# A change to a kernel

A Trainium2 kernel in raw Bass. Each change is traced through the code before it is run; then its result is given, and at the end why.

## The inputs

From the reference program:

~~~python
kernel_name = 'mk_seq_preln_d2_jaxref_r8_31c526'
~~~

The reference program's inputs, by name, type and shape:

~~~text
L0_attn_x: float32 [2, 1024, 128]
L0_attn_Wq: float32 [128, 128]
L0_attn_bq: float32 [128]
L0_attn_Wk: float32 [128, 128]
L0_attn_bk: float32 [128]
L0_attn_Wv: float32 [128, 128]
L0_attn_bv: float32 [128]
L0_attn_Wo: float32 [128, 128]
L0_attn_bo: float32 [128]
L0_ffn_w_gate: float32 [352, 128]
L0_ffn_w_up: float32 [352, 128]
L0_ffn_w_down: float32 [128, 352]
L1_attn_log_A: float32 [128, 32]
L1_attn_B_w: float32 [32, 128]
L1_attn_B_b: float32 [32]
L1_attn_C_w: float32 [32, 128]
L1_attn_C_b: float32 [32]
L1_attn_D_skip: float32 [128]
L1_attn_dt_w: float32 [128, 128]
L1_attn_dt_b: float32 [128]
L1_ffn_gate_w: float32 [128, 8]
L1_ffn_w1: float32 [8, 128, 512]
L1_ffn_b1: float32 [8, 512]
L1_ffn_w2: float32 [8, 512, 128]
L1_ffn_b2: float32 [8, 128]
~~~

## The kernel

This version passes the check below. Parts that the changes do not touch are left out, as marked.

~~~python
from contextlib import ExitStack
import numpy as np
import concourse.bass as bass
from concourse import mybir
F32 = mybir.dt.float32
BF16 = mybir.dt.bfloat16
F32R = mybir.dt.float32r
I32 = mybir.dt.int32
ALU = mybir.AluOpType
ACT = mybir.ActivationFunctionType
AX = mybir.AxisListType
P = 128
BATCH = 2
SEQ = 1024
TOKENS = BATCH * SEQ
D = 128
TILES = TOKENS // P
BANK = 512
CHUNKS = TOKENS // BANK
EPS = 1e-5
HEADS = 16
HD = D // HEADS
QUAD = 4
PASSES = BATCH * HEADS // QUAD
QC = QUAD * HD
KT = SEQ // P
PARTS = 3
PROD = PARTS * PARTS * HD
ROWS = 96
ATT_SCALE = 1.0 / float(np.sqrt(np.float32(HD)))
VW = 16
STEPS = 2 * KT
MAX_TILES = 2
SETS = 3
# ... lines 35 to 38 left out
FFN = 352
# ... lines 40 to 42 left out
NSTATE = 32
EXPERTS = 8
# ... lines 45 to 49 left out
def build_kernel(nc, i, out):
    ctx = ExitStack()
    def sb(name, shape, dt=F32):
        return ctx.enter_context(nc.sbuf_tensor(name, shape, dt))
    def sem(name):
        return ctx.enter_context(nc.semaphore(name))
    with ctx:
        ps = ctx.enter_context(nc.psum_tensor("ps", [P, 8, BANK], F32))
        x = sb("x", [P, TILES, D])
        xc = sb("xc", [P, TILES, D])
        sq = sb("sq", [P, TILES, D])
# ... lines 61 to 74 left out
        sel_b = sb("sel_b", [P, NSTATE], BF16)
        wgate = sb("wgate", [P, EXPERTS])
        b1r = sb("b1r", [EXPERTS * HT, P])
        b2 = sb("b2", [EXPERTS, D])
        tri = sb("tri", [P, EXPERTS, EXPERTS])
        ssm_t = sb("ssm_t", [P, 3, D])
        b1t = sb("b1t", [P, (EXPERTS + 2) * HT])
        b1_now = sb("b1_now", [P, 2, HT])
        phase = ExitStack()
        def sb(name, shape, dt=F32):
            return phase.enter_context(nc.sbuf_tensor(name, shape, dt))
        w4 = sb("w4", [P, 4, D])
        perm = sb("perm", [P, 2, P])
        cos = sb("cos", [P, SEQ])
        sin = sb("sin", [P, SEQ])
        rot = sb("rot", [P, 2, 3, BANK])
        rest = sb("rest", [P, 2, BANK])
        parts = sb("parts", [P, CHUNKS, PARTS, BANK], BF16)
# ... lines 93 to 98 stand in the diff
        wt = sb("wt", [P, 6, D])
        bqk = sb("bqk", [P, 2])
        bperm = sb("bperm", [P, 2, 2])
# ... lines 102 to 112 stand in the diff
        fe = sb("fe", [P, 2, QMAX])
        fblk = sb("fblk", [P, 2, 3, QMAX // QB])
        hid = sb("hid", [P, 2, QMAX])
        hid_q = sb("hid_q", [P, 2, QMAX])
        hid_t = sb("hid_t", [P, 3, BANK])
        gu = sb("gu", [P, 2, 2, QMAX])
        phase.close()
        dbx = sb("dbx", [P, RING, SEQ])
        hst = sb("hst", [P, RING, SEQ])
        cbr = sb("cbr", [P, RING, SEQ])
        hc = sb("hc", [P, RING, SEQ])
        ln_u = sb("ln_u", [P, SEQ])
        a_neg = sb("a_neg", [P, NSTATE])
        dt = sb("dt", [P, TOKENS])
        dtx = sb("dtx", [P, TOKENS])
        zt = sb("zt", [P, TOKENS])
        bc32 = sb("bc32", [P, 2, TOKENS])
        bcp = sb("bcp", [P, TOKENS], BF16)
# ... lines 131 to 136 left out
        act_t = sb("act_t", [P, 2, HT, BANK])
        act_h = sb("act_h", [P, 2, HT, BANK], F32R)
        act_l = sb("act_l", [P, 2, HT, BANK], F32R)
        gate = sb("gate", [P, 2, TOKENS])
        term = sb("term", [P, BANK])
# ... lines 142 to 151 left out
        q_dram = nc.dram_tensor("q_dram", (PASSES, 2, PARTS, QC, BANK), BF16, kind="Internal").ap()
        k_dram = nc.dram_tensor("k_dram", (PASSES, 2, PARTS, QC, BANK), BF16, kind="Internal").ap()
        o_dram = nc.dram_tensor("o_dram", (PASSES, P, SEQ), F32, kind="Internal").ap()
        c_dram = nc.dram_tensor("c_dram", (EXPERTS, TOKENS), F32, kind="Internal").ap()
        s_dram = nc.dram_tensor("s_dram", (BATCH, NSTATE, SEQ), F32, kind="Internal").ap()
        r_dram = nc.dram_tensor("r_dram", (BATCH, HEADS, SEQ), F32, kind="Internal").ap()
# ... lines 158 to 162 left out
        s_rstd = sem("s_rstd")
        s_normed = sem("s_normed")
        s_turned = sem("s_turned")
        s_xt = sem("s_xt")
        s_v1 = sem("s_v1")
        s_p1 = sem("s_p1")
        s_wt_ps = sem("s_wt_ps")
        s_wt = sem("s_wt")
        s_proj = sem("s_proj")
        s_rope_read = sem("s_rope_read")
        s_rope = sem("s_rope")
        s_part1 = sem("s_part1")
        s_rest = sem("s_rest")
        s_part2 = sem("s_part2")
        s_part3 = sem("s_part3")
        s_parts_out = [sem(f"s_parts_out{n}") for n in range(CHUNKS)]
        s_v_ps = sem("s_v_ps")
        s_v = sem("s_v")
# ... lines 181 to 186 stand in the diff
        s_nrow = [sem(f"s_nrow{n}") for n in range(2)]
        s_st = sem("s_st")
        s_exp = sem("s_exp")
        s_pv = sem("s_pv")
        s_o = sem("s_o")
        s_o_out = [sem(f"s_o_out{n}") for n in range(2)]
        s_vq = sem("s_vq")
        s_od = [sem(f"s_od{n}") for n in range(2)]
        s_num = sem("s_num")
        s_rden = sem("s_rden")
        s_ready = sem("s_ready")
        s_att = sem("s_att")
        s_y = sem("s_y")
        s_res = sem("s_res")
        s_out = sem("s_out")
        s_wf = sem("s_wf")
        s_wfz = sem("s_wfz")
        s_quant = sem("s_quant")
# ... lines 205 to 232 left out
        s_c_out = [sem(f"s_c_out{n}") for n in range(BATCH)]
# ... lines 234 to 252 left out
        s_mstep = sem("s_mstep")
# ... lines 254 to 274 left out
        def bc(ap2, n):
            return ap2.unsqueeze(2).to_broadcast([ap2.shape[0], ap2.shape[1], n])
        def abar(slot):
            return ps[:, 2 + 2 * (slot % 2):4 + 2 * (slot % 2), :].rearrange("p k t -> p (k t)")
        def norm_dve_a(k, h):
            a, b = h * TILES // 2, (h + 1) * TILES // 2
            dve_step(nc.vector.tensor_reduce(stat[:, 0, a:b], x[:, a:b, :], AX.X, ALU.add))
# ... lines 282 to 286 left out
        def norm_dve_var(k, h):
            a, b = h * TILES // 2, (h + 1) * TILES // 2
            nc.vector.wait_ge(s_squared, 2 * k + h + 1)
            nc.vector.tensor_reduce(stat[:, 2, a:b], sq[:, a:b, :], AX.X, ALU.add).then_inc(s_var, 1)
# ... lines 291 to 300 left out
        def norm_act(k, h):
# ... lines 302 to 308 left out
            nc.scalar.activation(sq[:, a:b, :], xc[:, a:b, :], ACT.Square).then_inc(s_squared, 1)
# ... lines 310 to 317 left out
        def turn_pe(k, g, bank=None):
# ... lines 319 to 322 left out
            for j in range(4):
                mm = nc.tensor.transpose(ps[:, bank, j * P:(j + 1) * P], xc[:, 4 * g + j, :], ident[:])
            mm.then_inc(s_turned, 1)
        def turn_act(k, g, bank=None):
# ... lines 327 to 330 left out
            if k == 3:
                nc.scalar.wait_ge(s_skip, BATCH)
            nc.scalar.activation(xt[:, g * BANK:(g + 1) * BANK], ps[:, bank, :], ACT.Copy).then_inc(s_xt, 1)
# ... lines 334 to 339 left out
        def quant(n, src, dst, ready, free=None, scaled=None, before_last=None):
# ... lines 341 to 344 left out
            if n >= 2:
                nc.vector.wait_ge(s_quant, n - 1)
            dve_step(nc.vector.tensor_reduce(blk[:, 0], blocks(src), AX.X, ALU.max, apply_absolute_value=True))
            dve_step(nc.vector.tensor_scalar(blk[:, 1], blk[:, 0], 1.0 / 6.0, 1e-12, ALU.mult, ALU.max))
            dve_step(nc.vector.reciprocal(blk[:, 2], blk[:, 1]))
            dve_step(nc.vector.scalar_tensor_tensor(blocks(q), blocks(src), BELOW, bc(blk[:, 2], QB), ALU.mult, ALU.mult))
            if scaled:
                scaled()
            dve_step(nc.vector.tensor_scalar(e.bitcast(I32), q.bitcast(I32), EXP_BITS, HALF_BIT,
                                             ALU.bitwise_and, ALU.bitwise_or))
            dve_step(nc.vector.tensor_scalar(e, e, 1.5, 2.0 ** 22, ALU.max, ALU.mult))
            dve_step(nc.vector.tensor_tensor(q, q, e, ALU.add))
            dve_step(nc.vector.tensor_tensor(q, q, e, ALU.subtract))
            if before_last:
                before_last()
            if free:
                nc.vector.wait_ge(*free)
            nc.vector.tensor_tensor(blocks(dst), blocks(q), bc(blk[:, 1], QB), ALU.mult).then_inc(s_quant, 1)
# ... lines 363 to 368 stand in the diff
            for h in range(2):
                sp.dma_start(x[:, 8 * h:8 * h + 8, :], xv[:, 8 * h:8 * h + 8, :]).then_inc(s_x[h], 16)
            sp.dma_start(ident[:], i["ident"]).then_inc(s_const, 16)
            for n, w in enumerate(("Wq", "Wk", "Wv", "Wo")):
                sp.dma_start(w4[:, n, :], i["L0_attn_" + w]).then_inc(s_const, 16)
            sp.dma_start(perm[:], i["perm"].rearrange("n p c -> p n c")).then_inc(s_const, 16)
            for n, b in enumerate(("bq", "bk")):
                sp.dma_start(bqk[:, n:n + 1], i["L0_attn_" + b].rearrange("(p o) -> p o", o=1)).then_inc(s_const, 16)
            sp.dma_start(cos[:], i["cos"]).then_inc(s_const, 16)
            sp.dma_start(sin[:], i["sin"]).then_inc(s_const, 16)
            for b, t in (("bv", bv_all), ("bo", bo_all)):
                sp.dma_start(t[:], i["L0_attn_" + b].rearrange("(o c) -> o c", o=1).to_broadcast([P, D])).then_inc(s_const, 16)
            sp.wait_ge(s_fill, 1)
            for n in range(SETS):
                for k, t in enumerate((qs[n], ks[n])):
                    sp.dma_start(t[PROD:ROWS].rearrange("n f (a h) t -> n (f a) (h t)", h=2), fill[:, k]).then_inc(s_set, 16)
            sp.wait_ge(s_wfz, 1)
            for n, w in enumerate(("gate", "up")):
# ... lines 387 to 392 left out
            sp.dma_start(wdt[:], i["L1_attn_dt_w"]).then_inc(s_w34, 16)
            sp.dma_start(cols[:, 0:1], col("dt_b")).then_inc(s_w34, 16)
            sp.dma_start(cols[:, 3:4], col("D_skip")).then_inc(s_w34, 16)
            for n in range(4):
                rows = slice(NSTATE * n, NSTATE * (n + 1))
                for m, w in enumerate("BC"):
                    sp.dma_start(wbc[rows, m], i[f"L1_attn_{w}_w"]).then_inc(s_w34, 16)
                    sp.dma_start(cols[rows, 1 + m:2 + m], col(w + "_b")).then_inc(s_w34, 16)
            sp.dma_start(log_a[:], i["L1_attn_log_A"]).then_inc(s_w34, 16)
            sp.dma_start(sel[:], i["sel"]).then_inc(s_w34, 16)
            sp.dma_start(wgate[:], i["L1_ffn_gate_w"]).then_inc(s_w34, 16)
            sp.dma_start(b1r[:], i["L1_ffn_b1"].rearrange("e (h p) -> (e h) p", p=P)).then_inc(s_w34, 16)
            sp.dma_start(b2[:], i["L1_ffn_b2"]).then_inc(s_w34, 16)
            sp.dma_start(tri[:], i["tri"]).then_inc(s_w34, 16)
            def store_parts(u):
                c, kind = divmod(u, 2)
                sp.wait_ge(s_part3, u + 1)
                dst = (q_dram, k_dram)[kind]
# ... lines 411 to 416 stand in the diff
                        "o n (d h) t -> (o n d) (h t)", h=QUAD).unsqueeze(1).to_broadcast([PARTS * HD, PARTS, QUAD * BANK])).then_inc(s_qk[p], 16)
                    for a in range(PARTS):
                        sp.dma_start(ks[p][HD * PARTS * a:HD * PARTS * (a + 1), f], k_dram[bass.ds(it, 1), f].rearrange(
                            "o n (d h) t -> d (o n) (h t)", h=QUAD)).then_inc(s_qk[p], 16)
                sp.dma_start(qs[p][PROD:PROD + 2], fill[0:16, 0, 0:BANK]).then_inc(s_qk[p], 16)
            def store_maxima(it, p, half):
                sp.wait_ge(s_nmax, 2 * it + half + 1)
                for z in range(4):
                    sp.dma_start(
                        qs[p][PROD:PROD + 2, half].rearrange("n h (q t) -> n (h q) t", t=P)[:, :, 32 * z:32 * z + 32],
                        nmax_t[32 * z:32 * z + 32, half, :]).then_inc(s_nrow[half], 16)
            def store_out(it, half):
                sp.wait_ge(s_o, 2 * it + half + 2)
                sp.dma_start(o_dram[bass.ds(it, 1), :, half * BANK:(half + 1) * BANK].rearrange("o r t -> (o r) t"),
                             o_sb[:, half, :]).then_inc(s_o_out[half], 16)
            for u in range(CHUNKS):
                store_parts(u)
            for n in range(CHUNKS):
# ... lines 435 to 440 stand in the diff
            for n in range(CHUNKS):
                sp.wait_ge(s_parts_out[n], 16 * QUAD * 2)
            store_maxima(0, 0, 0)
            store_maxima(0, 0, 1)
            def one_pass(it, p, more, again=None):
                if more:
                    store_maxima(it + 1, (p + 1) % SETS, 0)
# ... lines 448 to 453 stand in the diff
                    store_maxima(it + 1, (p + 1) % SETS, 1)
            def load_out(b):
                sp.wait_ge(s_o_out[0], 16 * (4 * b + 4 + 1))
                sp.wait_ge(s_o_out[1], 16 * (4 * b + 4 + 1))
                rows = o_dram[4 * b:4 * b + 4].rearrange("q (h r) t -> (q h) r t", r=32)
                sp.dma_start(den[:, b], rows[:, HD]).then_inc(s_od[b], 16)
                sp.dma_start(num[:, b * SEQ:(b + 1) * SEQ], rows[:, 0:HD]).then_inc(s_num, 16)
                sp.wait_ge(s_rden, b + 1)
                sp.dma_start(r_dram[b].rearrange("h (c t) -> (h c) t", c=P // HEADS), den[:, b]).then_inc(s_od[b], 16)
                sp.wait_ge(s_od[b], 32)
                sp.dma_start(rden[:, b], r_dram[b].unsqueeze(1).to_broadcast([HEADS, HD, SEQ])).then_inc(s_num, 16)
                sp.wait_ge(s_num, 32 * (b + 1))
                sp.sem_inc(s_ready, 1)
            with sp.Fori(0, PASSES // SETS) as r:
                for p in range(SETS):
                    one_pass(SETS * r + p, p, True, (SETS * r + p + SETS) % PASSES)
            load_out(0)
            one_pass(PASSES - 2, 0, True)
            one_pass(PASSES - 1, 1, False)
            load_out(1)
            def load_expert(e, p):
                sp.dma_start(w12[p][:, 0], i["L1_ffn_w1"][bass.ds(e, 1)].rearrange("o c h -> c (o h)")).then_inc(s_w12[p], 16)
                sp.dma_start(w12[p][:, 1].rearrange("p (t c) -> p t c", c=D),
                             i["L1_ffn_w2"][bass.ds(e, 1)].rearrange("o (t p) c -> p (o t) c", p=P)).then_inc(s_w12[p], 16)
            def load_gate(e, p):
                sp.dma_start(gate[:, p], c_dram[bass.ds(e, 1)].to_broadcast([P, TOKENS])).then_inc(s_gate[p], 16)
# ... lines 480 to 482 left out
            def load_c(b, n, slot):
                m = NSTATE * b + n
                if not (isinstance(m, int) and m < RING):
                    sp.wait_ge(s_hc, m - RING + 1)
                sp.dma_start(cbr[:, slot], s_dram[b, bass.ds(n, 1)].to_broadcast([P, SEQ])).then_inc(s_c[slot], 16)
            for b in range(BATCH):
                sp.wait_ge(s_bc, 4 * (b + 1))
                sp.dma_start(s_dram[b], bc32[0:NSTATE, 1, b * SEQ:(b + 1) * SEQ]).then_inc(s_c_out[b], 16)
# ... lines 491 to 495 left out
            for b in range(BATCH):
# ... lines 497 to 515 left out
        def _(pool):
# ... lines 517 to 523 left out
            for n in range(SETS):
# ... lines 525 to 540 left out
            def values(it, p):
                nc.gpsimd.tensor_copy(vq[p][:, :, :, 0:HD], v[:, bass.ds(it, 1)].rearrange(
                    "p o k (h d) -> p (o k) h d", d=HD)).then_inc(s_vq, 1)
            pool.wait_ge(s_v, 4)
            for p in range(SETS):
                values(p, p)
            with pool.Fori(1, PASSES // SETS) as r:
                for p in range(SETS):
                    pool.wait_ge(s_pv, STEPS * (SETS * (r - 1) + p + 1))
                    values(SETS * r + p, p)
            for p in range(PASSES % SETS):
                pool.wait_ge(s_pv, STEPS * (SETS * (PASSES // SETS - 1) + p + 1))
                values(PASSES - PASSES % SETS + p, p)
# ... lines 554 to 557 left out
            def outflow(b, n, slot, turn):
# ... lines 559 to 561 left out
                if not (isinstance(m, int) and m < RING):
                    pool.wait_ge(s_y3, m - RING + 1)
                nc.gpsimd.tensor_tensor(hc[:, slot], hst[:, slot], cbr[:, slot], ALU.mult).then_inc(s_hc, 1)
            for b in range(BATCH):
# ... lines 566 to 571 left out
            def split_weights(e, p):
                pool.wait_ge(s_w12[p], 16 * (e + 2 - p))
                nc.gpsimd.tensor_tensor(w12_h[:, p], w12[p], zero[:].unsqueeze(2).to_broadcast([P, 2, HIDDEN]),
# ... lines 575 to 577 left out
            pool.wait_ge(s_hc, BATCH * NSTATE)
            pool.wait_ge(s_skip, BATCH)
# ... lines 580 to 589 left out
        def _(act):
# ... lines 591 to 601 left out
            for u in range(2 * CHUNKS):
                b = u % 2
                act.wait_ge(s_rope, u + 1)
                if u >= CHUNKS:
                    act.wait_ge(s_parts_out[u % CHUNKS], 16 * QUAD)
# ... lines 607 to 613 left out
            def one_pass(it, first, between={}):
                for s in range(STEPS):
                    if s in between:
                        between[s]()
                    for j in range(4):
                        n = 4 * s + j
                        if j == 0 and s >= 2:
                            act.wait_ge(s_pv, STEPS * it + s - 1)
                        act.wait_ge(s_st, 4 * STEPS * it + n + 1)
                        nc.scalar.activation(prob[:, n % 8], ps[:, 4 + (first + n) % 3], ACT.Exp,
                                             scale=ATT_SCALE).then_inc(s_exp, 1)
                    if s == KT:
                        evacuate(it, 0)
                evacuate(it, 1)
            def evacuate(it, half):
                act.wait_ge(s_pv, STEPS * it + KT * (half + 1))
                act.wait_ge(s_o_out[half], 16 * (it + 1))
                nc.scalar.activation(o_sb[:, half], ps[:, 7], ACT.Copy).then_inc(s_o, 1)
            for half in range(2):
                act.sem_inc(s_o_out[half], 16)
            with act.Fori(0, PASSES // SETS) as r:
                for p in range(SETS):
                    one_pass(SETS * r + p, 4 * STEPS * p)
            one_pass(PASSES - 2, 0)
# ... lines 638 to 642 left out
            def turned_x(g, bank):
                act.wait_ge(s_turned, 4 + g + 1)
                act.wait_ge(s_v_ps, 4)
                nc.scalar.activation(xt[:, g * BANK:(g + 1) * BANK], ps[:, bank, :], ACT.Copy).then_inc(s_xt, 1)
            def turned_hidden(g):
                for j in range(3):
                    rows = min(P, FFN - j * P)
# ... lines 650 to 652 left out
                    nc.scalar.activation(hid_t[0:rows, j], ps[0:rows, 4 + j], ACT.Copy).then_inc(s_ht, 1)
            def evacuated(p):
                g, m = divmod(p, 2)
                w = slice(m * 2 * FFN, (m + 1) * 2 * FFN)
# ... lines 657 to 664 left out
            one_pass(PASSES - 1, 4 * STEPS, {
# ... lines 666 to 687 left out
            def z_projected(c):
                w = slice(c * BANK, (c + 1) * BANK)
                act.wait_ge(s_zps, 3 * c + 1)
                nc.scalar.activation(zt[:, w], ps[:, 3], ACT.Identity, bias=cols[:, 0:1]).then_inc(s_z, 1)
            def softplus_exp(b):
                w = slice(b * SEQ, (b + 1) * SEQ)
# ... lines 694 to 697 left out
            def first_parts(b):
                w = slice(b * SEQ, (b + 1) * SEQ)
                act.wait_ge(s_bc, 4 * (b + 1))
                nc.scalar.activation(bcp[:, w], bc32[:, 0, w], ACT.Copy).then_inc(s_bp, 1)
            def softplus_ln(b):
                w = slice(b * SEQ, (b + 1) * SEQ)
# ... lines 704 to 707 left out
            def second_parts(b):
                w = slice(b * SEQ, (b + 1) * SEQ)
# ... lines 710 to 723 left out
            def factors(b, n, slot):
                m = NSTATE * b + n
                if not (isinstance(m, int) and m < 2):
                    act.wait_ge(s_scan, m - 1)
                nc.scalar.activation(abar(slot), dt[:, b * SEQ:(b + 1) * SEQ], ACT.Exp,
                                     scale=a_neg[:, bass.ds(n, 1)]).then_inc(s_abar, 1)
# ... lines 730 to 732 left out
            for b in range(BATCH):
# ... lines 734 to 742 left out
            def turn_and_round(g):
                turn_act(3, g)
                nc.scalar.activation(xh[:, g * BANK:(g + 1) * BANK], ps[:, g], ACT.Copy).then_inc(s_xh, 1)
# ... lines 746 to 769 left out
            for n in range(2):
                act.wait_ge(s_combt_ps, n + 1)
                nc.scalar.activation(comb_t[:, n * SEQ:(n + 1) * SEQ].rearrange("e (g t) -> e g t", t=BANK), ps[0:EXPERTS, 4:6],
                                     ACT.Copy).then_inc(s_combt, 1)
            for c in range(CHUNKS):
                act.wait_ge(s_b2, c + 1)
                nc.scalar.activation(acc[:, c * BANK:(c + 1) * BANK], ps[:, 4 + c % 2], ACT.Copy).then_inc(s_acc, 1)
# ... lines 777 to 786 left out
        def _(dve):
# ... lines 788 to 797 left out
            for u in range(2 * CHUNKS):
                c, kind = divmod(u, 2)
                b = u % 2
                t0 = (c % 2) * BANK
                dve.wait_ge(s_proj, u + 1)
                if u >= 2:
                    dve.wait_ge(s_rest, u - 1)
                nc.vector.scalar_tensor_tensor(rot[:, b, 0], ps[:, 4 + 2 * b], bperm[:, 0, kind:kind + 1],
                                               cos[:, t0:t0 + BANK], ALU.add, ALU.mult)
                ins = nc.vector.scalar_tensor_tensor(rot[:, b, 1], ps[:, 5 + 2 * b], bperm[:, 1, kind:kind + 1],
                                                     sin[:, t0:t0 + BANK], ALU.add, ALU.mult)
                ins.then_inc(s_rope_read, 1)
                dve.wait_ge(s_rope_read, u + 1)
                nc.vector.tensor_tensor(rot[:, b, 2], rot[:, b, 0], rot[:, b, 1], ALU.add).then_inc(s_rope, 1)
            for g in range(4):
                b, k0 = divmod(4 * g, KT)
                dve.wait_ge(s_v_ps, g + 1)
                for j in range(4):
                    ins = nc.vector.tensor_tensor(v[:, 4 * b:4 * b + 4, k0 + j, :],
                                                  ps[:, g, j * P:(j + 1) * P].rearrange("p (q c) -> p q c", c=QC),
                                                  bv_all[:].rearrange("p (q c) -> p q c", c=QC), ALU.add)
                ins.then_inc(s_v, 1)
# ... lines 820 to 835 stand in the diff
            with dve.Fori(1, PASSES - 1) as it:
                maxima(it)
            def inverse_denominators(b):
                dve.wait_ge(s_od[b], 16)
                nc.vector.reciprocal(den[:, b], den[:, b]).then_inc(s_rden, 1)
            def attention_out(b):
                w = slice(b * SEQ, (b + 1) * SEQ)
                dve.wait_ge(s_ready, b + 1)
                nc.vector.tensor_tensor(num[:, w], num[:, w], rden[:, b], ALU.mult).then_inc(s_att, 1)
                for g in (2 * b, 2 * b + 1):
                    dve_step(nc.vector.tensor_tensor(x[:, 4 * g:4 * g + 4, :], x[:, 4 * g:4 * g + 4, :],
                                                     bo_all[:].unsqueeze(1).to_broadcast([P, 4, D]), ALU.add))
                    dve.wait_ge(s_y, g + 1)
                    nc.vector.tensor_tensor(x[:, 4 * g:4 * g + 4, :], x[:, 4 * g:4 * g + 4, :],
                                            ps[:, 4 * b + g % 2, :].rearrange("p (t c) -> p t c", c=D), ALU.add).then_inc(s_res, 1)
            inverse_denominators(0)
            maxima(PASSES - 1)
            attention_out(0)
            dve.wait_ge(s_res, 2)
            norm_dve_a(1, 0)
            dve.wait_ge(s_qk[SETS - 1], LOADS * (PASSES // SETS + 1))
            quant(0, wf[:], wfq[:], (s_wf, 16 * 5), scaled=lambda: norm_dve_var(1, 0), before_last=lambda: norm_dve_scale(1, 0))
            quant(1, x_half(xc, 0), x_half(sq, 0), (s_normed, 3))
            def hidden(g, **order):
                for m in range(2):
                    p = 2 * g + m
                    w = slice(m * 2 * FFN, (m + 1) * 2 * FFN)
                    dve.wait_ge(s_silu, 2 * p + 2)
                    nc.vector.tensor_tensor(hid[:, g % 2, w], gu[:, g % 2, 0, w], gu[:, g % 2, 1, w],
                                            ALU.mult).then_inc(s_hid, 1)
                quant(HID_PIECE[g], hid[:, g % 2], hid_q[:, g % 2], (s_hid, 2 * g + 2), **order)
            def down(g):
                dve.wait_ge(s_down, g + 1)
                nc.vector.tensor_tensor(x[:, 4 * g:4 * g + 4, :], x[:, 4 * g:4 * g + 4, :],
                                        ps[:, 7].rearrange("p (t c) -> p t c", c=D), ALU.add).then_inc(s_res, 1)
            hidden(0, scaled=lambda: inverse_denominators(1))
            attention_out(1)
            dve.wait_ge(s_res, 4)
            norm_dve_a(1, 1)
            hidden(1, scaled=lambda: norm_dve_var(1, 1), before_last=lambda: norm_dve_scale(1, 1))
            down(0)
            quant(4, x_half(xc, 1), x_half(sq, 1), (s_normed, 4))
# ... lines 878 to 883 left out
            def bc_projected(c):
                w = slice(c * BANK, (c + 1) * BANK)
# ... lines 886 to 888 left out
            def softplus_u(b):
                w = slice(b * SEQ, (b + 1) * SEQ)
# ... lines 891 to 894 left out
            def softplus_lost(b):
                w = slice(b * SEQ, (b + 1) * SEQ)
                dve.wait_ge(s_u, b + 1)
                dve_step(nc.vector.scalar_tensor_tensor(dt[:, w], dtx[:, w], 1.0, dt[:, w], ALU.subtract, ALU.subtract))
            def softplus_dt(b):
                w = slice(b * SEQ, (b + 1) * SEQ)
# ... lines 901 to 903 left out
            def inflow_factor(b):
                w = slice(b * SEQ, (b + 1) * SEQ)
# ... lines 906 to 924 left out
            def inflow(b, n, slot):
                m = NSTATE * b + n
                dve.wait_ge(s_bb, m + 1)
                if not (isinstance(m, int) and m < RING):
                    dve.wait_ge(s_scan, m - RING + 1)
                nc.vector.tensor_tensor(dbx[:, slot].rearrange("p (k t) -> p k t", k=2),
                                        dtx[:, b * SEQ:(b + 1) * SEQ].rearrange("p (k t) -> p k t", k=2),
                                        ps[:, 0:2], ALU.mult).then_inc(s_dbx, 1)
            def scan(b, n, slot):
# ... lines 934 to 936 left out
                if not (isinstance(m, int) and m < RING):
                    dve.wait_ge(s_hc, m - RING + 1)
                nc.vector.tensor_tensor_scan(hst[:, slot], abar(slot), dbx[:, slot], 0.0, ALU.mult, ALU.add).then_inc(s_scan, 1)
            def skip(b):
                w = slice(b * SEQ, (b + 1) * SEQ)
# ... lines 942 to 953 left out
            for b in range(BATCH):
# ... lines 955 to 961 left out
                dve.wait_ge(s_dt, 2 * BATCH)
# ... lines 963 to 966 left out
                for n in range(NSTATE - RING, NSTATE):
                    if NSTATE * b + n + 1 < BATCH * NSTATE:
# ... lines 969 to 972 left out
            skip(BATCH - 1)
            norm_dve_var(3, 0)
            add_scanned(1)
            def lower_x(c):
                w = slice(c * BANK, (c + 1) * BANK)
# ... lines 978 to 984 left out
            def next_bias(e, p):
                nc.vector.tensor_scalar(b1_now[:, p], b1t[:, bass.ds(HT * e, HT)], 1.0, None, ALU.mult).then_inc(s_b1_now, 1)
# ... lines 987 to 1004 left out
            l_e = lg[:].unsqueeze(3).to_broadcast(shape)
            l_j = lg[:].unsqueeze(2).to_broadcast(shape)
            nc.vector.tensor_tensor(gt[:], l_j, l_e, ALU.is_gt)
            dve_step(nc.vector.tensor_tensor(eq[:], l_j, l_e, ALU.is_equal))
            dve_step(nc.vector.tensor_tensor(eq[:], eq[:], tri[:].unsqueeze(1).to_broadcast(shape), ALU.mult))
            dve_step(nc.vector.tensor_tensor(gt[:], gt[:], eq[:], ALU.add))
            dve_step(nc.vector.tensor_reduce(rank[:], gt[:], AX.X, ALU.add))
            nc.vector.tensor_reduce(top[:, 0], lg[:], AX.X, ALU.max)
# ... lines 1013 to 1015 left out
            dve_step(nc.vector.tensor_reduce(top[:, 1], rank[:], AX.X, ALU.add))
# ... lines 1017 to 1026 left out
            def combine(k, u):
                m = UNITS * k + u
                e, c = divmod(u, CHUNKS)
                w = slice(c * BANK, (c + 1) * BANK)
# ... lines 1031 to 1065 left out
        def _(pe):
# ... lines 1067 to 1071 left out
            for n in range(2):
                mm = nc.tensor.matmul(ps[:, 5, 2 * D + 2 * n:2 * D + 2 * n + 2], perm[:, n], bqk[:], start=True, stop=True)
            mm.then_inc(s_wt_ps, 1)
            turn_pe(0, 0)
            turn_pe(0, 1)
            pe.wait_ge(s_wt, 3)
            for u in range(2 * CHUNKS):
                if u == CHUNKS - 1:
                    turn_pe(0, 2)
                    turn_pe(0, 3)
                c, kind = divmod(u, 2)
                pe.wait_ge(s_xt, c + 1)
                if u >= 2:
                    pe.wait_ge(s_rope_read, u - 1)
                for n in range(2):
                    mm = nc.tensor.matmul(ps[:, 4 + 2 * (u % 2) + n], wt[:, 2 * kind + n, :],
                                          xt[:, c * BANK:(c + 1) * BANK], start=True, stop=True)
                mm.then_inc(s_proj, 1)
            for g in range(4):
                pe.wait_ge(s_xt, 4)
                for j in range(4):
                    t = 4 * g + j
# ... lines 1094 to 1108 stand in the diff
                    half, kt = divmod(s, KT)
# ... lines 1110 to 1125 stand in the diff
            def products(it, p, s):
                half, kt = divmod(s, KT)
                if s == 0:
                    pe.wait_ge(s_vq, it + 1)
                if kt == 0:
                    pe.wait_ge(s_o, 2 * it + half + 1)
                pe.wait_ge(s_exp, 4 * STEPS * it + 4 * s + 4)
                for j in range(QUAD):
# ... lines 1134 to 1148 stand in the diff
                    pe.wait_ge(s_exp, 4 * STEPS * PASSES)
                for g in (2 * b, 2 * b + 1):
                    for j in range(4):
                        t = 4 * g + j
                        mm = nc.tensor.matmul(ps[:, 4 * b + g % 2, j * P:(j + 1) * P], num[:, t * P:(t + 1) * P], wt[:, 5, :],
                                              start=True, stop=True)
                    mm.then_inc(s_y, 1)
            def turn_weights():
                pe.wait_ge(s_quant, 1)
                pe.wait_ge(s_res, 2)
                for n in range(2):
                    for j in range(3):
                        rows = min(P, FFN - j * P)
                        nc.tensor.transpose(ps[:, 1 + n, j * P:j * P + rows], wfq[0:rows, (3 * n + j) * D:(3 * n + j + 1) * D],
                                            ident[0:rows, 0:rows])
                for j in range(3):
                    rows = min(P, FFN - j * P)
                    mm = nc.tensor.transpose(ps[0:rows, 3, j * D:(j + 1) * D], wfq[:, 6 * D + j * P:6 * D + j * P + rows], ident[:])
                mm.then_inc(s_wft_ps, 1)
            def turn_x(g, bank):
                for j in range(4):
                    mm = nc.tensor.transpose(ps[:, bank, j * P:(j + 1) * P], sq[:, 4 * g + j, :], ident[:])
                mm.then_inc(s_turned, 1)
            def gate_up(p):
                if p % 4 == 0:
                    pe.wait_ge(s_xt, 4 + p // 2 + 2)
                for n in range(2):
                    if p:
                        pe.wait_ge(s_silu, 2 * p - 1 + n)
                    for t in range(2):
                        mm = nc.tensor.matmul(ps[:, 2 * n + t, 0:FFN], xt[:, (2 * p + t) * P:(2 * p + t + 1) * P],
                                              wgu_t[:, n, :], start=True, stop=True)
                    mm.then_inc(s_gu, 1)
            def turn_hidden(g):
                pe.wait_ge(s_quant, HID_PIECE[g] + 1)
                for j in range(3):
                    rows = min(P, FFN - j * P)
                    if g:
                        pe.wait_ge(s_ht, 3 * g - 3 + j + 1)
                    for t in range(4):
                        mm = nc.tensor.transpose(ps[0:rows, 4 + j, t * P:(t + 1) * P],
                                                 hid_q[:, g % 2, t * FFN + j * P:t * FFN + j * P + rows], ident[:])
                    mm.then_inc(s_ht_ps, 1)
            def down(g):
                pe.wait_ge(s_ht, 3 * g + 3)
                if g:
                    pe.wait_ge(s_res, 4 + g)
                else:
                    pe.wait_ge(s_o, 2 * PASSES + 1)
                for t in range(4):
                    for j in range(3):
                        rows = min(P, FFN - j * P)
                        mm = nc.tensor.matmul(ps[:, 7, t * D:(t + 1) * D], hid_t[0:rows, j, t * P:(t + 1) * P],
                                              wd_t[0:rows, j, :], start=(j == 0), stop=(j == 2))
                mm.then_inc(s_down, 1)
            def turn_first_x():
                pe.wait_ge(s_quant, 2)
# ... lines 1206 to 1212 stand in the diff
            project_out(1)
            pe.wait_ge(s_res, 4)
            turn_hidden(0)
            down(0)
            turn_hidden(1)
            down(1)
            pe.wait_ge(s_quant, X_PIECE[1] + 1)
            turn_x(2, 4)
            turn_x(3, 5)
            for p in range(4, PAIRS):
                gate_up(p)
            pe.wait_ge(s_w34, 16 * N_W34)
            pe.wait_ge(s_silu, 2 * PAIRS)
            nc.tensor.transpose(ps[:, 0, 0:D], wdt[:], ident[:])
            for n in range(2):
                nc.tensor.transpose(ps[:, 0, (n + 1) * D:(n + 2) * D], wbc[:, n], ident[:])
            nc.tensor.transpose(ps[:, 0, 3 * D:3 * D + EXPERTS * HT], b1r[:],
# ... lines 1230 to 1236 left out
            def project(c):
                pe.wait_ge(s_xt, 8 + max(c, 1) + 1)
                for n in range(3):
# ... lines 1240 to 1244 left out
                    nc.tensor.matmul(ps[:, 3 - n], ssm_t[:, n], xt[:, c * BANK:(c + 1) * BANK],
# ... lines 1246 to 1254 left out
            def rows(b, n):
                m = NSTATE * b + n
                pick = sel_b[:, bass.ds(n, 1)].to_broadcast([P, P])
                if not (isinstance(m, int) and m < 1):
                    pe.wait_ge(s_dbx, m)
                for k in range(2):
                    mm = nc.tensor.matmul(ps[:, k], pick, bcp[:, b * SEQ + k * BANK:b * SEQ + (k + 1) * BANK],
                                          start=True, stop=True)
                mm.then_inc(s_bb, 1)
            def total(b, n, slot):
                m = NSTATE * b + n
                first = isinstance(n, int) and n == 0
                last = isinstance(n, int) and n == NSTATE - 1
                pe.wait_ge(s_hc, m + 1)
                if first and b:
                    pe.wait_ge(s_skip, b)
                for k in range(2):
                    mm = nc.tensor.matmul(ps[:, 6 + k], ident[:], hc[:, slot, k * BANK:(k + 1) * BANK], start=first, stop=last)
                mm.then_inc(s_y3, 1)
# ... lines 1274 to 1277 left out
            def turn_y(b):
                pe.wait_ge(s_skip, b + 1)
                for g in (2 * b, 2 * b + 1):
                    for j in range(4):
                        t = 4 * g + j
                        mm = nc.tensor.transpose(ps[:, g, j * P:(j + 1) * P], zt[:, t * P:(t + 1) * P], ident[:])
                    mm.then_inc(s_yt, 1)
            LAG = RING - 1
            for b in range(BATCH):
                pe.wait_ge(s_bp3, b + 1)
                for n in range(RING):
                    rows(b, n)
# ... lines 1290 to 1292 left out
                with pe.Fori(1, NSTATE // RING) as k:
                    for n in range(RING):
                        rows(b, RING * k + n)
                        total(b, RING * k + n - LAG, (n + 1) % RING)
            pe.wait_ge(s_dbx, BATCH * NSTATE)
            turn_y(0)
            for n in range(LAG):
                total(BATCH - 1, NSTATE - LAG + n, (n + 1) % RING)
# ... lines 1301 to 1308 left out
            def first_product(k, u):
                m = UNITS * k + u
                e, c = divmod(u, CHUNKS)
                w = slice(c * BANK, (c + 1) * BANK)
                if c == 0:
                    pe.wait_ge(s_w_l, 2 * k + e + 1)
                for h in range(HT):
                    pe.wait_ge(s_gelu, HT * m + h + 1)
                    cols = slice(h * P, (h + 1) * P)
                    split_product(ps[:, h], w12_h[:, e, 0, cols], w12_l[:, e, 0, cols], xh[:, w], xl[:, w],
                                  True, True).then_inc(s_l1, 1)
            def second_product(k, u):
# ... lines 1321 to 1323 left out
                for h in range(HT):
                    if h % 2 == 0:
                        pe.wait_ge(s_act_l, 2 * m + h // 2 + 1)
                    cols = slice(h * D, (h + 1) * D)
                    mm = split_product(ps[:, 6 + u % 2], w12_h[:, e, 1, cols], w12_l[:, e, 1, cols],
                                       act_h[:, u % 2, h], act_l[:, u % 2, h], h == 0, h == HT - 1)
                mm.then_inc(s_l2, 1)
            def turn_back(c):
# ... lines 1332 to 1334 left out
                for j in range(4):
                    mm = nc.tensor.transpose(ps[:, 4 + c % 2, j * P:(j + 1) * P], acc[:, c * BANK + j * P:c * BANK + (j + 1) * P], ident[:])
                mm.then_inc(s_back, 1)
# ... lines 1338 to 1340 left out
            pe.wait_ge(s_scan, BATCH * NSTATE)
            for t in range(TILES):
                pe.wait_ge(s_xt, 12 + t // 4 + 1)
                mm = nc.tensor.matmul(ps[:, 4, t * EXPERTS:(t + 1) * EXPERTS], xt[:, t * P:(t + 1) * P], wgate[:],
                                      start=True, stop=True)
            mm.then_inc(s_lgps, 1)
# ... lines 1347 to 1352 left out
            for n in range(2):
                if n:
                    pe.wait_ge(s_combt, n)
                for t in range(8 * n, 8 * n + 8):
                    mm = nc.tensor.transpose(ps[0:EXPERTS, 4 + t // 4 % 2, (t % 4) * P:(t % 4 + 1) * P], comb[:, t, :], ident[:])
                mm.then_inc(s_combt_ps, 1)
            pe.wait_ge(s_combt, 2)
            for c in range(CHUNKS):
                if c >= 2:
                    pe.wait_ge(s_acc, c - 1)
                nc.tensor.matmul(ps[:, 4 + c % 2], b2[:], comb_t[:, c * BANK:(c + 1) * BANK], start=True, stop=True).then_inc(s_b2, 1)
# ... lines 1364 to 1384 left out
def constants():
    f32 = np.float32
    inv = f32(1.0) / np.power(f32(10000.0), np.arange(0, HD, 2, dtype=f32) / f32(HD)).astype(f32)
    ang = (np.arange(SEQ, dtype=f32)[:, None] * inv[None, :]).astype(f32).astype(np.float64)
    ang = np.concatenate([ang, ang], axis=-1).T
    sign = np.where(np.arange(HD) % 2 == 0, -1.0, 1.0)[:, None]
    order = np.arange(P).reshape(HEADS // QUAD, QUAD, HD).transpose(0, 2, 1).ravel()
# ... lines 1392 to 1406 left out
def kernel(**inputs):
# ... lines 1408 to 1415 left out
    out = nc.dram_tensor("out_x", (BATCH, SEQ, D), F32, kind="ExternalOutput").ap()
# ... lines 1417 to 1419 left out
~~~

## The check

Each version is built for the chip and then run in the instruction-level simulator with its race detector on. The run must end, and the outputs must be finite and agree with the reference within bounds. A version can fail by a data race, a semaphore race, a deadlock, NaN or inf, wrong values, a read of memory that it has not written, or a refusal by the build. The simulator fills memory that was never written with NaN and refuses most reads of bytes that still belong to an earlier tile.

## Change 1, to the kernel above

~~~diff
--- before.py
+++ after.py
@@ -93,6 +93,7 @@
         fill = sb("fill", [4 * (ROWS - PROD), 2, 2 * BANK], BF16)
         stacks = [[sb(f"{w}{n}", [ROWS, 2, QUAD, BANK], BF16) for w in ("qs", "ks")] for n in reversed(range(SETS))][::-1]
         qs, ks = ([pair[n] for pair in stacks] for n in range(2))
+        qm, km = ([sb(f"{w}{n}", [P, 2, BANK], BF16) for n in range(SETS)] for w in ("qm", "km"))
         prob = sb("prob", [P, 8, BANK])
         vq = [sb(f"vq{n}", [P, KT, QUAD, VW]) for n in range(SETS)]
         v = sb("v", [P, PASSES, KT, QC])
@@ -102,11 +103,12 @@
         bv_all = sb("bv_all", [P, D])
         bo_all = sb("bo_all", [P, D])
         nmax = sb("nmax", [P, 2, 16])
+        nmax_k = sb("nmax_k", [P, 2, 2, QUAD, 4])
         nmax_p = sb("nmax_p", [P, 32], BF16)
         nmax_t = sb("nmax_t", [P, 2, 32], BF16)
         o_sb = sb("o_sb", [P, 2, BANK])
         den = sb("den", [P, BATCH, HEADS * SEQ // P])
-        rden = sb("rden", [P, BATCH, SEQ])
+        rden = sq[:].rearrange("p (b t) c -> p b (t c)", b=BATCH)
         num = sb("num", [P, TOKENS])
         phase.close()
         fx = sb("fx", [P, 2, QMAX])
@@ -181,6 +183,7 @@
         s_fill = sem("s_fill")
         s_set = sem("s_set")
         s_qk = [sem(f"s_qk{n}") for n in range(SETS)]
+        s_qm = [sem(f"s_qm{n}") for n in range(SETS)]
         s_score = sem("s_score")
         s_max = sem("s_max")
         s_nmax = sem("s_nmax")
@@ -363,6 +366,7 @@
         N_CONST = 6 + 4 + 2
         N_W34 = 3 + 16 + 6
         LOADS = 16 * (2 * (PARTS + 1) + 1)
+        HEAD_LOADS = 16 * 2 * 3 * QUAD
         @block.sync
         def _(sp):
             xv = i["L0_attn_x"].rearrange("b (t p) c -> p (b t) c", p=P)
@@ -411,6 +415,15 @@
                 for g in range(QUAD):
                     sp.dma_start(dst[4 * (c // 2) + g, c % 2].rearrange("n c t -> c n t"),
                                  parts[QC * g:QC * g + QC, u % CHUNKS]).then_inc(s_parts_out[u % CHUNKS], 16)
+            def load_heads(it, p):
+                for f in range(2):
+                    for h in range(QUAD):
+                        q, k = (t[bass.ds(it, 1), f].rearrange("o n (d h) t -> (o n d) h t", h=QUAD)[0:2 * HD, h]
+                                for t in (q_dram, k_dram))
+                        sp.dma_start(km[p][32 * h:32 * h + 32, f], k.unsqueeze(0).to_broadcast([2, 2 * HD, BANK])).then_inc(s_qm[p], 16)
+                        for a in range(2):
+                            sp.dma_start(qm[p][32 * h + 16 * a:32 * h + 16 * a + 16, f],
+                                         q[HD * a:HD * a + HD].unsqueeze(0).to_broadcast([2, HD, BANK])).then_inc(s_qm[p], 16)
             def load(it, p):
                 for f in range(2):
                     sp.dma_start(qs[p][0:PROD, f], q_dram[bass.ds(it, 1), f].rearrange(
@@ -435,6 +448,7 @@
                 sp.wait_ge(s_parts_out[n], 16 * QUAD)
             sp.wait_ge(s_set, 16 * 2 * SETS)
             for p in range(SETS):
+                load_heads(p, p)
                 load(p, p)
             for u in range(CHUNKS, 2 * CHUNKS):
                 store_parts(u)
@@ -448,6 +462,7 @@
                 store_out(it, 0)
                 if again is not None:
                     sp.wait_ge(s_pv, STEPS * (it + 1))
+                    load_heads(again, p)
                     load(again, p)
                 store_out(it, 1)
                 if more:
@@ -820,16 +835,20 @@
             def maxima(it):
                 for half in range(2):
                     for n in range(16):
-                        t = 16 * half + n
-                        dve.wait_ge(s_score, 32 * it + t + 1)
-                        nc.vector.tensor_reduce(nmax[:, half, n:n + 1], ps[:, 2 * (t % 2):2 * (t % 2) + 2, :],
-                                                AX.XY, ALU.max, negate=True).then_inc(s_max, 1)
-                    w = 2 * (2 * it + half)
+                        u = 16 * half + n
+                        qt, kk, pair = n // 4, n % 4 // 2, n % 2
+                        dve.wait_ge(s_score, 32 * it + u + 1)
+                        nc.vector.tensor_reduce(nmax_k[:, half, kk, 2 * pair:2 * pair + 2, qt], ps[:, 2 * pair:2 * pair + 2, :],
+                                                AX.X, ALU.max, negate=True).then_inc(s_max, 1)
+                    w = 3 * (2 * it + half)
                     dve.wait_ge(s_max, 32 * it + 16 * half + 16)
+                    nc.vector.tensor_tensor(nmax[:, half], nmax_k[:, half, 0].rearrange("p h q -> p (h q)"),
+                                            nmax_k[:, half, 1].rearrange("p h q -> p (h q)"), ALU.min).then_inc(s_mstep, 1)
+                    dve.wait_ge(s_mstep, w + 1)
                     nc.vector.tensor_copy(nmax_p[:, 0:16], nmax[:, half]).then_inc(s_mstep, 1)
-                    dve.wait_ge(s_mstep, w + 1)
+                    dve.wait_ge(s_mstep, w + 2)
                     nc.vector.tensor_tensor(nmax_p[:, 16:32], nmax[:, half], nmax_p[:, 0:16], ALU.subtract).then_inc(s_mstep, 1)
-                    dve.wait_ge(s_mstep, w + 2)
+                    dve.wait_ge(s_mstep, w + 3)
                     dve.wait_ge(s_nrow[half], 64 * it)
                     nc.vector.transpose(nmax_t[:, half, :], nmax_p[:]).then_inc(s_nmax, 1)
             maxima(0)
@@ -1094,15 +1113,17 @@
                     mm = nc.tensor.matmul(ps[:, g, j * P:(j + 1) * P], xt[:, t * P:(t + 1) * P], wt[:, 4, :],
                                           start=True, stop=True)
                 mm.then_inc(s_v_ps, 1)
-            def score_half(it, p, t, kk):
-                half, h, q = t // 16, t % 16 // 4, t % 4
-                if kk == 0 and not (isinstance(it, int) and it == 0 and t < 2):
-                    pe.wait_ge(s_max, 32 * it + t - 1)
-                mm = nc.tensor.matmul(ps[:, 2 * (t % 2) + kk], qs[p][:, half, h, q * P:(q + 1) * P],
-                                      ks[p][:, kk, h, :], start=True, stop=True)
-                if kk == 1:
-                    mm.then_inc(s_score, 1)
-            def one_pass(it, p, first, more, loads=None, between={}):
+            def score_pair(it, p, u):
+                half, qt, kk, pair = u // 16, u % 16 // 4, u % 4 // 2, u % 2
+                if not (isinstance(it, int) and it == 0 and u < 2):
+                    pe.wait_ge(s_max, 32 * it + u - 1)
+                for n in range(2):
+                    rows = slice(32 * (2 * pair + n), 32 * (2 * pair + n + 1))
+                    mm = nc.tensor.matmul(ps[:, 2 * pair + n], qm[p][rows, half, qt * P:(qt + 1) * P],
+                                          km[p][rows, kk, :], start=True, stop=True)
+                mm.then_inc(s_score, 1)
+            def one_pass(it, p, first, loads, more, between={}):
+                pe.wait_ge(s_qk[p], LOADS * loads)
                 for s in range(STEPS):
                     if s in between:
                         between[s]()
@@ -1110,16 +1131,15 @@
                     if kt == 0:
                         pe.wait_ge(s_nrow[half], 64 * (it + 1))
                     if more and s == 0:
-                        pe.wait_ge(s_qk[(p + 1) % SETS], LOADS * loads)
-                    todo = [(MAX_TILES * s + n // 2, n % 2) for n in range(2 * MAX_TILES)] if more else []
+                        pe.wait_ge(s_qm[(p + 1) % SETS], HEAD_LOADS * (loads + (p + 1) // SETS))
                     for j in range(QUAD):
                         n = 4 * s + j
                         if n >= 3:
                             pe.wait_ge(s_exp, 4 * STEPS * it + n - 2)
                         nc.tensor.matmul(ps[:, 4 + (first + n) % 3], ks[p][:, kt // 4, j, kt % 4 * P:(kt % 4 + 1) * P],
                                          qs[p][:, half, j, :], start=True, stop=True).then_inc(s_st, 1)
-                        for t, kk in todo[len(todo) * j // 4:len(todo) * (j + 1) // 4]:
-                            score_half(it + 1, (p + 1) % SETS, t, kk)
+                        if more and j % 2:
+                            score_pair(it + 1, (p + 1) % SETS, MAX_TILES * s + j // 2)
                         if s >= 1 and j == (QUAD - 1 if more else QUAD - 2):
                             products(it, p, s - 1)
                 products(it, p, STEPS - 1)
@@ -1134,15 +1154,14 @@
                     mm = nc.tensor.matmul(ps[32 * j:32 * j + VW, 7], vq[p][:, kt, j, :], prob[:, (4 * s + j) % 8],
                                           start=(kt == 0), stop=(kt == KT - 1))
                 mm.then_inc(s_pv, 1)
-            pe.wait_ge(s_qk[0], LOADS)
+            pe.wait_ge(s_qm[0], HEAD_LOADS)
             pe.wait_ge(s_v, 4)
-            for t in range(32):
-                score_half(0, 0, t, 0)
-                score_half(0, 0, t, 1)
+            for u in range(32):
+                score_pair(0, 0, u)
             with pe.Fori(0, PASSES // SETS) as r:
                 for p in range(SETS):
-                    one_pass(SETS * r + p, p, 4 * STEPS * p, True, r + 1 + (p + 1) // SETS)
-            one_pass(PASSES - 2, 0, 0, True, PASSES // SETS + 1)
+                    one_pass(SETS * r + p, p, 4 * STEPS * p, r + 1, True)
+            one_pass(PASSES - 2, 0, 0, PASSES // SETS + 1, True)
             def project_out(b):
                 pe.wait_ge(s_att, b + 1)
                 if b:
@@ -1206,7 +1225,7 @@
                 turn_x(0, 0)
                 pe.wait_ge(s_wft, 3)
                 turn_x(1, 1)
-            one_pass(PASSES - 1, 1, 4 * STEPS, False, between={1: lambda: project_out(0), 8: turn_weights, 12: turn_first_x})
+            one_pass(PASSES - 1, 1, 4 * STEPS, PASSES // SETS + 1, False, between={1: lambda: project_out(0), 8: turn_weights, 12: turn_first_x})
             pe.wait_ge(s_wft, 3)
             for p in range(4):
                 gate_up(p)
~~~

### Trace

1. Hunks in order.
- Allocations: `qm`/`km`, six tiles `[P, 2, BANK]` BF16, placed after the `qs`/`ks` stacks. `nmax_k` is new. `rden` becomes a view of `sq`.
- Semaphores: `s_qm[0..2]`, with `HEAD_LOADS = 16*2*3*QUAD` = 384.
- SP: `load_heads` is issued before each `load`, at the start and in `one_pass`.
- DVE `maxima`: reduces per head over banks 2*pair and 2*pair+1, adds a `min`, and has three `s_mstep` increments per half.
- PE: `score_pair` replaces `score_half`, using 32-row tiles into banks 0-3. `one_pass` takes `loads`, waits `s_qk[p]` on entry, and waits `s_qm[(p+1)%SETS]` for the next scores. The prologue waits `s_qm[0]` instead of `s_qk[0]`.

2. Are the head stacks right? The flattened `(o n d)` rows 0:16 are parts 0 and 1 of one head. `km` rows 32h..32h+31 hold k0,k1,k0,k1. `qm` rows 32h+16a.. hold part a twice, so q0,q0,q1,q1. The contraction gives all four products. The increments per load are 2*4*(1+2)*16 = 384, which equals `HEAD_LOADS`. Every row 0..127 of both tiles is written, so no unwritten read appears.

3. Are the row tiles legal? The rows start at 0, 32, 64 and 96, with 32 rows on both operands. The PSUM page (PSUM — Partial Sum Buffer) says different row tiles must not write one bank at the same time. Here row tile 2*pair+n goes only to bank 2*pair+n, so no two row tiles share a bank. The score product at K=96 uses banks 4-6 and the value product uses bank 7.

4. Is a bank reused too early? For u=0,1 of pass 0 there is no wait. For u=2, `s_max >= 1` covers the reduce of u=0, the previous user of banks 0-1. For u=31, `s_max >= 30` covers u=29. At pass 1, u=0 waits 31, which covers u=30. The increment sits on the second matmul, and TensorE matmuls complete in program order, so `s_score` covers both banks.

5. `maxima`: u = 16*half + 4*qt + 2*kk + pair on both engines. The output `nmax_k[:, half, kk, 2*pair:2*pair+2, qt]` is `[P, 2]`, matching the two banks reduced over X. The flattened `(h q)` matches the old index 4h+q. `min` of negated maxima is the negated maximum. `s_max >= 32*it+16*half+16` precedes the read. `s_mstep` is 3 per half: w=0 waits 1, 2, 3, and half 1 starts with w=3. At it=7, half 1, w=45. Within `maxima` the count is consistent; further uses of `s_mstep` would be in unprinted lines. Rewriting `nmax_k` comes after the `w+1` wait of its reader.

6. `rden[:, b]` is `sq[:, 8b:8b+8]`. For b=0 the DMA lands before `s_ready` 1 and is read by the multiply with `s_att`. PE waits `s_att`, then `s_y` and `s_res` follow, and only then does norm 1 use sq half 0. Half 1 follows the same route through `attention_out(1)`, before `norm_dve_a(1, 1)`. The first normalisation finished long before through the projection chain. No clash shows in the printed lines.

7. `s_qm` counts in PE: prologue set 0 >= 1 load. it=0: set 1 >= 1. it=1: set 2 >= 1. it=2: set 0 >= 1+1 = 2. it=3,4,5: set 1 >= 2, set 2 >= 2, set 0 >= 3. it=6: set 1 >= 3. SP loads set 0 with 0,3,6, set 1 with 1,4,7, and set 2 with 2,5,0. Every wait can be met. Overwriting `qm[p]` after `s_pv >= 16*(it+1)` comes after its score reads, which were in pass it-1.

8. What did the removed `s_qk` wait in front of the scores protect besides PE's reads? `load` ends with
`sp.dma_start(qs[p][PROD:PROD + 2], fill[0:16, 0, 0:BANK]).then_inc(s_qk[p], 16)`,
and `store_maxima` writes `qs[p][PROD:PROD + 2, half]`, the same bytes. Formerly PE waited `s_qk[0] >= LOADS`, then `s_score`, `s_max` and `s_nmax` carried that completion to SP before `store_maxima`.

9. Follow pass 0 now. SP issues `load_heads(0, 0)` and then `load(0, 0)`, including the fill write of rows 72-73. It then waits `s_parts_out` only, and in `store_maxima(0, 0, 0)` waits `s_nmax >= 1`. That value descends from `s_score`, and PE's scores waited `s_qm[0] >= 384` and `s_v >= 4`. `s_qm[0]` counts only the qm/km DMAs. The first wait on `s_qk[0]` is at PE's entry to `one_pass(0, ...)`, which comes after the scores and does not lead back to this SP store. So the fill DMA and the maxima DMA both write rows 72-73 of `qs[0]` with no semaphore between them.

10. Could the shared SP queue order them? The DMA page (DMA: Bandwidth & Descriptors) says two DMAs through the same engine and queue are not ordered in their writes, and only the full completion semaphore is. The passing code also waits `s_set` on SP before `load` rewrites those very rows. A queue-order rescue therefore has no support.

11. Middle trip: at it=2 SP issues `load_heads(5, 2)` and `load(5, 2)`. `store_maxima(5, 2, 0)` comes in SP's pass 4 behind `s_nmax >= 11`, whose scores waited `s_qm[2] >= 768`. `s_qk[2] >= 2*LOADS` is waited only on entering pass 5. The same pair is unordered there. Pass 7 on set 1 is alike.

12. A second place: the third load of set 2, the dummy load of pass 0, is never waited on `s_qm[2]`, whose highest wait is 768 of 1152. DVE's wait on `s_qk[SETS - 1]` counts only the qs2/ks2 loads. From the phase start, qm2 lies at 97280-99328 and km2 at 103424-105472. Later phase buffers such as `bc32` may cover these bytes, but `RING` is not printed, so this stays possible rather than shown.

13. Space grows by 12288 + 256 - 8192 = 4352 bytes in this phase. The total cannot be formed from the printed lines.

14. Weighing: arithmetic, banks, counts and the `sq` alias hold. The unordered double write of `qs[p]` rows 72-73 exists on every schedule, first at pass 0. The possible stale dummy load ranks below it. If the fill did land last the maxima would be lost, but the race detector should report the pair first. The forecast is a data race.

Verdict before the run: it fails with a data race (chance of passing: 8 in 100).

### Result

The version failed with a semaphore race.

~~~text
SemaphoreRace: The program ends on core 0 but no engine of the core is ordered after these semaphore increments. Wait for each on core 0 before the program ends (a plain Pool drain also waits for Pool's own DMAs):
  semaphore $134 s_qm2: SP (I-567) (incremented it to 784), SP (I-568) (incremented it to 800), SP (I-573) (incremented it to 816), 20 more, and last SP (I-650) (incremented it to 1152)
~~~

## Trying a fix

Step 12 names the unwaited third load: `load_heads(0, 2)`, issued in pass 5, supplies 24 increments, 784 to 1152 on `s_qm2`, above PE's highest wait, 768. DVE must wait for 1152 beside `s_qk[SETS - 1]`. The missing `s_qk` order of steps 9 and 11 is mended too.

~~~diff
--- before.py
+++ after.py
@@ -455,4 +455,5 @@
             for n in range(CHUNKS):
                 sp.wait_ge(s_parts_out[n], 16 * QUAD * 2)
+            sp.wait_ge(s_qk[0], LOADS)
             store_maxima(0, 0, 0)
             store_maxima(0, 0, 1)
@@ -874,4 +875,5 @@
             norm_dve_a(1, 0)
             dve.wait_ge(s_qk[SETS - 1], LOADS * (PASSES // SETS + 1))
+            dve.wait_ge(s_qm[SETS - 1], HEAD_LOADS * (PASSES // SETS + 1))
             quant(0, wf[:], wfq[:], (s_wf, 16 * 5), scaled=lambda: norm_dve_var(1, 0), before_last=lambda: norm_dve_scale(1, 0))
             quant(1, x_half(xc, 0), x_half(sq, 0), (s_normed, 3))
@@ -1132,4 +1134,5 @@
                         pe.wait_ge(s_nrow[half], 64 * (it + 1))
                     if more and s == 0:
+                        pe.wait_ge(s_qk[(p + 1) % SETS], LOADS * (loads + (p + 1) // SETS))
                         pe.wait_ge(s_qm[(p + 1) % SETS], HEAD_LOADS * (loads + (p + 1) // SETS))
                     for j in range(QUAD):
~~~

The DVE wait reaches 384 * 3 = 1152, so it covers the last load before DVE reuses the phase's bytes. The `s_qk` waits put each fill write before the maxima write of the same rows. Every count belongs to a load already issued without need of the waiting engine, so no deadlock should follow. A hidden fault in left-out lines, around `sq` or `s_mstep`, remains the main risk. Chance of passing: 84 in 100.

The patched version passed the check.

The pass confirms the DVE wait with the others in place; the patched version was not run on a chip. "DVE must wait" is too strong: a wait on any engine would count. The `s_qk` waits look like extra order; PE's gives up overlap of the next scores with the stack load. "Without need of the waiting engine" is false: `sp.wait_ge(s_pv, STEPS * (it + 1))` needs PE's earlier pass.

## Why change 1 failed

The deciding rule comes from the message: every increment by a DMA needs an engine ordered after it before the program ends. Before the change, the dummy load raised `s_qk[2]` alone, and DVE's wait on `s_qk[SETS - 1]` closed it. The change gave the same load a second semaphore without such a wait.

On a chip, harm is unlikely. The DMA page says a semaphore increment lands after every earlier write of its SDMA engine, across queues. The later `store_out(5, 1)` spans 128 partitions, so likely all 16 engines, and ACT waits for it before evacuating the second half of pass 6. The page thus gives an order for the writes, while the message speaks of the semaphore increments. No chip run shows it.

The trace in hindsight. Steps 9 to 11 argued for a data race on rows 72-73, and step 14 put it first; the simulator did not report it. The patched version adds waits against it, so its pass does not show whether they were needed. Step 10 quoted the rule that DMAs of one queue are unordered, but skipped the page's strongly ordered increment. After `load(0, 0)`, SP waits `sp.wait_ge(s_parts_out[n], 16 * QUAD * 2)` for later 32-partition stores, likely on all 16 engines. For the loop, `store_out(2, 1)` is issued after the fill, and ACT's `s_o_out` wait and SP's `s_o` wait bring its completion back before `store_maxima(5, 2, 0)`. So "with no semaphore between them" in step 9, "unordered there" in step 11 and "on every schedule" in step 14 do not hold by the page, nor does "has no support" in step 10. Step 9's "waits `s_parts_out` only" also misses the `s_part3` waits in `store_parts`. Whether the checker uses this route is not shown.

Step 12 found the true gap, yet treated it only as possible memory reuse, and step 14 ranked it second. Step 7 checked that waits can be met, never that final counts are waited.

To carry over. When a change adds a DMA semaphore, check that some engine is ordered after each of its increments before the program ends. Comparing each slot's final count with the highest wait on it finds a last load that is never consumed. A closing wait that an older semaphore of the same load already has shows one place where the new wait can stand.
